# A change to a kernel

A Trainium2 kernel in raw Bass. Each change is traced through the code before it is run; then its result is given, and at the end why.

## The inputs

From the reference program:

~~~python
kernel_name = 'mk_recurrent_d1_jaxref_r8_d2db1f'
~~~

The reference program's inputs, by name, type and shape:

~~~text
L0_attn_hidden_states: float32 [2, 1024, 512]
L0_attn_w_attn: float32 [512, 1536]
L0_attn_b_attn: float32 [1536]
L0_attn_w_proj: float32 [512, 512]
L0_attn_b_proj: float32 [512]
L0_ffn_gate: float32 [8, 16]
L0_ffn_kernel: float32 [512, 512]
L0_ffn_bias: float32 [512]
L0_ffn_lora_A: float32 [16, 32, 512]
L0_ffn_lora_B: float32 [16, 512, 32]
L0_ffn_lora_A_shared: float32 [32, 512]
L0_ffn_lora_B_shared: float32 [512, 32]
~~~

## The kernel

This version passes the check below. Parts that the changes do not touch are left out, as marked.

~~~python
from contextlib import ExitStack
import concourse.bass as bass
from concourse import mybir
F32 = mybir.dt.float32
BF16 = mybir.dt.bfloat16
F16 = mybir.dt.float16
I32 = mybir.dt.int32
ALU = mybir.AluOpType
AX = mybir.AxisListType
ACT = mybir.ActivationFunctionType
P = 128
BATCH, SEQ, HID = 2, 1024, 512
TOK = BATCH * SEQ
HEADS = 32
HD = HID // HEADS
KT = HID // P
HG = 4
DT_HEADS = P // HD
DTS = HEADS // DT_HEADS
STEPS = 4
CH = 512
CHUNKS = SEQ // CH
QT = SEQ // P
CT = CH // P
PIECES = 3
HALF = 64
PAIRS = HG // 2
PROD = 3 * HD
ALIBI0 = PROD
NEGMAX0 = PROD + PIECES
ROWS_MAX = NEGMAX0
ROWS_ALL = NEGMAX0 + 2
Q_PIECES = [0, 0, 1]
K_PIECES = [0, 1, 0]
STACKED = 16 * 2 * (2 * len(Q_PIECES) + 1)
NEGROWS = 16 * 2
NEG_UNIT = 2.0 ** 6
TWICE = {1.0: float.fromhex('0x1.0078p-7'), NEG_UNIT: float.fromhex('0x1.00a8p+41')}
QK_TOP = 2.0 ** 7
QK_CAP = 2.0
SCALE = 1.0 / HD
NEG = -3.0e38
EPS = 1e-5
HALVES = 2
PASSES = [(0, 0), (0, 1), (1, 0)]
X_SCALE = 2.0 ** 11
W_SCALE = 2.0 ** 14
EXPONENT = 0x7F800000
SMALLEST = 1e-18
VC = 2 * HD
LORAS, RANK, GROUPS = 16, 32, 8
GTOK = TOK // GROUPS
NR = LORAS * RANK
RC = 2 * RANK
UNITS = [(c, kb) for c in range(CHUNKS) for kb in range(CT * (c + 1))]
NU = len(UNITS)
SLOTS = 8
ROW = [t % 2 * (QT // 2) + t // 2 for t in range(QT)]
def slots(t, at):
    return ROW[t] * SLOTS + at
FILLS = [(((4, 0, 4),), slots(4, 0)), (((0, 0, 1), (2, 0, 3)), slots(0, 7)), (((5, 0, 4),), slots(5, 2)),
         (((1, 0, 2), (3, 0, 2)), slots(1, 6)), (((6, 0, 4),), slots(6, 3)), (((4, 4, 1), (6, 4, 3)), slots(4, 7)),
         (((7, 0, 4),), slots(7, 0)), (((3, 2, 2), (5, 4, 2)), slots(3, 6)), (((7, 4, 4),), slots(7, 4))]
MAXES = [(2 * pair + half, f) for pair in range(PAIRS) for f in range(len(FILLS)) for half in range(2)]
NM = len(MAXES)
PER_UNIT = NM // NU
HALF_U, HALF_M = NU // 2, NM // 2
RING, GATE_RING = 3, 4
QUARTER = CH // 2
PER_FFN = 4
GATE_ORDER = [4 * i + t for i in range(TOK // P // 4) for t in (0, 2, 1, 3)]
FIRST_MAXES = [(0, i) for i in range(NM)] + [(1, i) for i in range(HALF_M)]
PARTS = [(dt, b, 0, CHUNKS, DT_HEADS) for dt in range(DTS) for b in range(BATCH)][:-1]\
    + [(DTS - 1, BATCH - 1, 1, 1, HG), (DTS - 1, BATCH - 1, 0, 1, DT_HEADS)]
LAST = len(PARTS) - 1
ROUND_ODD = LAST - 1
LINKS = 3
NT = TOK // P
QK_AT = (3, 7)
NEG_AT = -(-NM // PER_FFN)
INVERSE_AT, NORMAL_AT = (CT, 2), (7, 5)
LAST_AT = {ROUND_ODD: (1, 5), LAST: (6, 9)}
WP_AT = 13
AHEAD, BY_ACT, BUFFERS = 14, 9, 5
THIRDS = range(KT - 1)
def firsts(i):
    return [(i, k) for k in THIRDS]
PROJ_AT = {(1, 0): firsts(0), (1, 2): firsts(1), (1, 4): firsts(2), (1, 6): firsts(3),
           (2, 0): firsts(4), (2, 2): firsts(5), (2, 4): firsts(6), (2, 6): firsts(7), (2, 8): firsts(8),
           (2, 9): [(0, 3)], (2, 10): [(1, 3)], (2, 11): [(2, 3)], (3, 0): [(3, 3)]}
for n in range(1, 10, 2):
    i = 9 + n // 2
    PROJ_AT[3, n], PROJ_AT[3, n + 1] = firsts(i)[:2], firsts(i)[2:]
for i in range(4, QT):
    PROJ_AT[3, 2 * (i - 3)].append((i, KT - 1))
ADD_ORDER = (*range(10), 14, 10, 15, 11, 12, 13)
END_POOL = (8, 9, 10, 11, 13)
def added_with(i):
    return ADD_ORDER.index(i) + 1
FILL = {0: ("qk", 0), 2: ("qk", 1), 4: ("qk", 2), 6: ("qk", 3), 7: ("neg",), 8: ("v",), 10: ("v",)}
WEIGHTS_AT = 3
EMPTY = {n + 1: what for n, what in FILL.items()}
def width(n):
    c, kb = UNITS[n]
    return CH - max(0, kb - CT * c) * P
def diagonal(n):
    c, kb = UNITS[n]
    return kb >= CT * c
def count_of(n):
    return 2 * PER_UNIT // 3 * (1 + n % 2)
def maxes_of(n, near, far):
    at = sum(map(count_of, range(n % HALF_U)))
    if n < HALF_U:
        return [(1, HALF_M + at + i) for i in range(0, count_of(n), 2)] if near else []
    return [(2, at + i) for i in range(0, count_of(n), 2)] if far else []
def rows_of(half, n):
    return slice(half * HALF, half * HALF + n)
class Plan:
    def __init__(self, trip, u):
        last = trip == DTS - 1
        after = STEPS - 1 - u if last else STEPS
        self.near, self.far = after >= 1, after >= 2
        self.qk = after >= 3
        self.v = {8: (6 + u, 1)} if trip == 0 and u < 2 else {8: (4 * (u % 2), 2), 10: (4 * (u % 2) + 2, 2)} if after >= 2 else {}
        self.neg = after >= 1
class Tally:
    def __init__(self, n=0):
        self.n = n
    def add(self, k=1):
        self.n += k
        return self.n
def attention_and_gate(nc, x, w_qk, w_v, b_qk, b_v, w_proj, b_proj, gate, w_ffn, b_ffn, lora_a, lora_b,
                       lora_as, lora_bs, ident_d, ident16_d, identb_d, mask_d, maskb_d, alibi_d, pick_d, ones_d, out):
    ctx = ExitStack()
    with ctx:
        def sb(name, shape, dt):
            return ctx.enter_context(nc.sbuf_tensor(name, shape, dt))
        def sem(name):
            return ctx.enter_context(nc.semaphore(name))
        sums_d = nc.dram_tensor("sums_d", [HEADS, TOK], F32, kind="Internal").ap()
        inv_d = nc.dram_tensor("inv_d", [HEADS, TOK], F32, kind="Internal").ap()
        alibi16_d = nc.dram_tensor("alibi16_d", [HEADS // HG, 2, PIECES, PAIRS * SEQ], F16, kind="Internal").ap()
        g_d = nc.dram_tensor("g_d", [TOK, HID], F32, kind="Internal").ap()
        xs = sb("xs", [P, HALVES, KT, TOK], F16)
        att = sb("att", [P, KT, TOK], F32)
        qks = [sb(f"qks{i}", [P, 2, PAIRS, SEQ], F16) for i in range(STEPS)]
        sc = [sb(f"sc{i}", [P, 2 * PAIRS, SEQ], F16) for i in range(STEPS)]
        va = [sb(f"va{b}", [P, QT, DT_HEADS, VC], F32) for b in range(BATCH)]
        probs = [sb(f"probs{i}", [P, HG, CH], F32) for i in range(3)]
# ... lines 150 to 158 left out
        inverse_p = sb("inverse_p", [P, 6], F32)
        scale = sb("scale", [P, 6], F32)
        back = sb("back", [P, 6], F32)
        back_proj = sb("back_proj", [P, 1], F32)
        bvs = sb("bvs", [P, KT], F32)
        ratio = sb("ratio", [P, 1], F32)
        ident16 = sb("ident16", [P, P], F16)
# ... lines 166 to 194 left out
        def pb(name, shape):
            return ctx.enter_context(nc.psum_tensor(name, shape, F32))
# ... lines 197 to 262 left out
        s_invb = sem("s_invb")
        s_am = sem("s_am")
        s_as = sem("s_as")
# ... lines 266 to 289 left out
        def f32view(t):
            return t[:, :, :].rearrange("p a b -> p (a b)").bitcast(F32)
        def q_of(u, half, rows, pair, lo, hi):
            return qks[u][rows_of(half, rows), 0, pair, lo:hi]
        def k_of(u, half, rows, pair, lo, hi):
            return qks[u][rows_of(half, rows), 1, pair, lo:hi]
# ... lines 296 to 321 left out
        invb = [f32view(sc[0])[:, b * SEQ:(b + 1) * SEQ] for b in range(BATCH)]
# ... lines 323 to 335 left out
        def dt_of(trip, ahead):
            return trip + ahead // STEPS
        def part_before(trip, u):
            return 2 * trip + u // 2 - 1 if u % 2 == 0 and (trip or u) else None
        def pieces_at(p):
            dt, b, c, chunks, _ = PARTS[p]
            t = invb[b][:, c * CH:(c + chunks) * CH].rearrange("p (c n) -> p c n", n=CH)
            return t, atp[:, dt, b, c:c + chunks, 0, :], atp[:, dt, b, c:c + chunks, 1, :], bvs[:, dt:dt + 1]
        def tile_of(t, i):
            return t[i // 4][:, i % 4, :]
        def repeated(a, at, n):
            return bass.AP(tensor=a.tensor, offset=a.offset, ap=[*a.ap[:at], [0, n], *a.ap[at:]])
        max_banks, misc_banks, scale_banks = [], [], []
        miscs_of_vector = []
        ahead_banks, last_banks = {}, {}
        def row(a):
            return bass.AP(tensor=a.tensor, offset=a.offset, ap=[[0, P], [1, HID]])
        @block.sync
        def _(sp):
            def load_x(i, lo, hi, sem):
                sp.dma_start(xin[i][:, lo:hi, :],
                             x[(4 * i + lo) * P:(4 * i + hi) * P, :].rearrange("(t p) d -> p t d", p=P)).then_inc(sem, 16)
            def load_wqk(g, dt):
                sp.dma_start(wqk[g][:, :, :], w_qk[bass.ds(dt * 2 + g, 1)].rearrange("g (k p) n -> p (g k) n", p=P))\
                  .then_inc(s_w[g], 16)
                sp.dma_start(bqk[g][:, :], b_qk[bass.ds(dt * 2 + g, 1)].rearrange("g p -> p g"),
                             allow_slow_non_contiguous=True).then_inc(s_w[g], 16)
            def load_wv(dt):
                sp.dma_start(wv[:, :, :], w_v.rearrange("(k p) n -> p k n", p=P)[:, :, bass.ds(dt * P, P)])\
                  .then_inc(s_wv, 16)
# ... lines 366 to 368 left out
            sp.dma_start(ident16[:, :], ident16_d).then_inc(s_ident, 16)
            sp.dma_start(watt[:, 0:4 * SEQ], w_qk.rearrange("g (k a) n -> (g k) (a n)", k=P // (2 * DTS))).then_inc(s_watt[0], 16)
            sp.dma_start(watt[:, 4 * SEQ:6 * SEQ], w_v.rearrange("(p a) n -> p (a n)", p=P)).then_inc(s_watt[1], 16)
            sp.dma_start(bqk_all[:, :], b_qk).then_inc(s_bqk, 16)
            load_x(1, 0, 4, s_x[1])
            sp.dma_start(alibi_in, alibi_d.rearrange("g a (h n) -> (g a h) n", n=SEQ)).then_inc(s_alibi, 16)
            load_wqk(0, 0)
            load_wv(0)
# ... lines 377 to 415 left out
            def neg_rows(trip, ahead):
                u = ahead % STEPS
                negs.add()
                sp.wait_ge(s_negT, negs.n)
                for half in range(2):
                    to, src = half * HALF + NEGMAX0, half * HALVES * PAIRS * QT
                    sp.dma_start(qks[u][to:to + HALVES, 0, :, :],
                                 negmaxT[src:src + HALVES * PAIRS * QT, :]).then_inc(s_negrows, 16)
            def store_raw(trip, u, c):
                accs.add()
                dt = dt_of(trip, u)
                g, b = u % 2, u // 2
                sp.wait_ge(s_acc_free, accs.n + 1)
                at = b * SEQ + c * CH
                sp.dma_start(att[g * 64:(g + 1) * 64, bass.ds(dt, 1), at:at + CH],
                             raw[c][0:P:2, :]).then_inc(s_raw[c], 16)
                sp.dma_start(sums_d[bass.ds(dt * DT_HEADS + g * HG, HG), at:at + CH],
                             raw[c][1:P:VC, :]).then_inc(s_raw[c], 16)
            sp.wait_ge(s_unit, 1)
# ... lines 435 to 454 left out
            vs.add(4)
            for c in range(CHUNKS):
                sp.sem_inc(s_raw[c], 32)
            def stretches(t, p):
                dt, b, c, chunks, heads = PARTS[p]
                at = b * SEQ + c * CH
                return t[dt * DT_HEADS:dt * DT_HEADS + heads, at:at + chunks * CH]\
                    .rearrange("h (a n) -> h a n", n=32 * chunks)
            def sums_in(p):
                dt, b, c, chunks, heads = PARTS[p]
                for k in range(c, c + chunks):
                    sp.wait_ge(s_raw[k], 32 * (1 + STEPS * dt + 2 * b + heads // HG))
                sp.dma_start(sums[p], stretches(sums_d, p)).then_inc(s_sums, 16)
            def store_inverses(p):
                sp.wait_ge(s_inv, p + 1)
                sp.dma_start(stretches(inv_d, p), inv[p]).then_inc(s_invst, 16)
            def inverses(p):
                sp.wait_ge(s_invst, 16 * (p + 1))
                dt, b, c, chunks, heads = PARTS[p]
                if dt:
                    sp.wait_ge(s_athi, 2 * (dt - 1) + b + 1)
                    sp.wait_ge(s_atlo, 2 * (dt - 1) + b + 1)
                src = inv_d[dt * DT_HEADS:dt * DT_HEADS + heads, b * SEQ + c * CH:b * SEQ + (c + chunks) * CH]
                sp.dma_start(invb[b][0:heads * HD, c * CH:(c + chunks) * CH],
                             bass.AP(tensor=src.tensor, offset=src.offset,
                                     ap=[[TOK, heads], [0, HD], [1, chunks * CH]])).then_inc(s_invb, 16)
            def load_four(to, src, i):
                sp.dma_start(to[i], src[i * 4 * P:(i + 1) * 4 * P, :].rearrange("(t p) d -> p t d", p=P)).then_inc(s_xg[i], 16)
            def outputs(lo, hi):
                for i in range(lo, hi):
                    pooled = sum(j <= i for j in END_POOL)
                    if i in END_POOL:
                        sp.wait_ge(s_res_pool, pooled)
                    else:
                        sp.wait_ge(s_res, i + 1 - pooled)
                    sp.dma_start(out[i * P:(i + 1) * P, :], xt[i // 4][:, i % 4, :]).then_inc(s_out, 16)
            def early_loads(trip, u):
                if trip < DTS - 1 and u < 2:
                    load_wqk(u, trip + 1)
                if trip < DTS - 1 and u == 2:
                    sp.wait_ge(s_wlo, 4 + 3 * trip)
                    load_wv(trip + 1)
            def step(trip, u, last):
                plan = Plan(trip, u)
                p = part_before(trip, u)
                vs.add(len(plan.v))
                if p is not None:
                    sums_in(p)
                if last and u == 2:
# ... lines 504 to 517 left out
                store_raw(trip, u, 0)
                if p is not None and not (last and u == 2):
                    store_inverses(p)
                    inverses(p)
                if plan.neg:
                    neg_rows(trip, u + 1)
                def next_weights():
                    early_loads(trip + (u + 1) // STEPS, (u + 1) % STEPS)
# ... lines 526 to 554 left out
        def _(pe):
# ... lines 556 to 569 left out
            def in_row(n, i):
                pe.wait_ge(s_col, 2 * i + 1)
                pe.transpose(at_all[i][0:n, 0:P], largest[:, 0:n], ident[:, :]).then_inc(s_row, 1)
            def on_all(n, i):
                pe.wait_ge(s_col, 2 * i + 2)
                pe.matmul(at_all[i][:, P:P + n], onesf[0:n, :], diag[0:n, 0:n], start=True, stop=True).then_inc(s_row, 1)
            def lora_prep(between):
                uses = Tally()
                def bank():
                    if uses.n >= 4:
                        pe.wait_ge(s_le, uses.n - 3)
                    uses.add()
                    return ring[(uses.n - 1) % 4]
# ... lines 583 to 625 left out
            def next_bank(banks, freed, tally, again=False):
                bank = turn.n % banks_now.n
                if users[bank]:
                    before, count = users[bank]
                    pe.wait_ge(before, count)
                banks.append(bank)
                users[bank] = (freed, tally.add())
                if not again:
                    turn.add()
                return fillp[bank]
            at_part = []
            def misc_bank(first, freed, tally, again=False):
                if first:
                    at_part[:] = [next_bank(misc_banks, freed, tally, again)]
                return at_part[0]
# ... lines 641 to 667 left out
            def max_pair(trip, ahead, i):
                u = ahead % STEPS
                h, f = MAXES[i]
                pair = h // 2
                if i == 0:
                    stacked.add(STACKED)
                    pe.wait_ge(s_stack, stacked.n)
                to = [next_bank(max_banks, s_mx_free, maxed) for half in range(2)]
                runs, _ = FILLS[f]
                at = 0
                for t, first, segments in runs:
                    w = segments * P
                    own = first + segments - 1 == t
                    last = at + w == CH
                    for half in range(2):
                        m = pe.matmul(to[half][:, at:at + w], q_of(u, half, ROWS_MAX, pair, t * P, (t + 1) * P),
                                      k_of(u, half, ROWS_MAX, pair, first * P, first * P + w), start=True,
                                      stop=not own)
                        if last and not own:
                            m.then_inc(s_mx, 1)
                    at += w
                    if own:
                        for e in range(2):
                            lo = at - P + e * HALF
                            for half in range(2):
                                rows = rows_of(half, HALF)
                                m = pe.matmul(to[half][:, lo:lo + HALF], maskb[rows, e, :],
                                              identb[rows, e, e * HALF:(e + 1) * HALF], start=False, stop=(e == 1))
                                if last and e == 1:
                                    m.then_inc(s_mx, 1)
            def neg_part(trip, again=False):
                bank = misc_bank(True, s_negT, negTs, again)
                negd.add()
                pe.wait_ge(s_neg, negd.n)
                m = pe.matmul(bank[0:HALVES * HG * QT, 0:P],
                              negmax[:, :, :, :].rearrange("p a b t -> p (a b t)"),
                              ident16[:, :], start=True, stop=True)
                m.then_inc(s_misc, 1)
# ... lines 706 to 725 left out
            def pv_part(trip, u, n):
# ... lines 727 to 731 left out
                if kb == 0:
                    chunks.add()
                    pe.wait_ge(s_acc_free, chunks.n)
                for h in range(HG):
                    m = pe.matmul(accp[VC * h:VC * (h + 1), CH - w:CH], va[b][:, kb, g * HG + h, :],
# ... lines 737 to 740 left out
            def qk_all(ahead, c):
                for k in range(KT):
                    qk_part(0, ahead, c * CH, CH, k)
            def v_all(half):
                for t in range(4):
                    v_part(0, 0, 4 * half, t, 4)
# ... lines 747 to 779 left out
            for i in range(NT):
# ... lines 781 to 793 left out
                if i % 2:
                    for n in (i - 1, i):
                        g, at = GATE_ORDER[n] // 2, GATE_ORDER[n] % 2 * P
                        rows = rows_of(g % 2, RC)
                        pe.matmul(ring[n % 4], axT[rows, g // 2 * GTOK + at:g // 2 * GTOK + at + P], bcat[rows, g // 2, :],
                                  start=False, stop=True).then_inc(s_ff, 1)
                if i in QK_AT:
                    qk_all(2, QK_AT.index(i))
# ... lines 802 to 819 left out
            def fill(trip, u, n, plan, part):
                what, *at = FILL.get(n, ("",))
                if what == "qk" and plan.qk and part < 2:
                    for k in range(KT // 2 * part, KT // 2 * (part + 1)):
                        qk_part(trip, u + 3, at[0] * QUARTER, QUARTER, k)
                if what == "v" and n in plan.v and part < plan.v[n][1]:
                    v_part(trip, (u // 2 + 1) % 2, plan.v[n][0], part, plan.v[n][1])
                if what == "neg" and plan.neg and part == 2:
                    neg_part(trip, not plan.far)
            def projected(i, k):
                to = (ahead_banks if i < AHEAD and k < KT - 1 else last_banks)[i]
                b, c = i // QT, i % QT // CT
                at = i % CT * P
                first = KT - 1 if i < AHEAD and k == KT - 1 else 0
                last = KT - 2 if i < AHEAD and k < KT - 1 else KT - 1
                for wa, xa in PASSES:
                    m = pe.matmul(to[:, :], atp[:, k, b, c, xa, at:at + P], wpp[wa][:, k, :],
                                  start=(k == first and (wa, xa) == PASSES[0]),
                                  stop=(k == last and (wa, xa) == PASSES[-1]))
# ... lines 839 to 842 left out
            def split_parts(n):
                pe.wait_ge(s_athi, n)
                pe.wait_ge(s_atlo, n)
# ... lines 846 to 856 left out
                    ahead_banks[i] = next_bank([], s_part_dve, Tally(i - BY_ACT))
                elif k == KT - 1:
                    last_banks[i] = next_bank([], s_y, Tally(i))
                projected(i, k)
            def step(trip, u, last):
                plan = Plan(trip, u)
                for n in range(NU):
                    todo = maxes_of(n, plan.near, plan.far)
                    def scores(pair):
                        if n < NU - 1:
                            score_part(trip, u, n + 1, pair)
                        elif plan.neg:
                            score_part(trip, (u + 1) % STEPS, 0, pair)
                    def maxes():
                        if todo:
                            ahead, i = todo.pop(0)
                            max_pair(trip, u + ahead, i)
                    scores(0)
                    if n % 2:
                        maxes()
                    fill(trip, u, n, plan, 0)
                    fill(trip, u, n, plan, 1)
                    if last:
                        for i, k in PROJ_AT.get((u, n), ()):
                            in_ring(i, k)
                    scores(1)
                    if n % 2 == 0:
                        maxes()
                    pv_part(trip, u, n)
                    maxes()
                    fill(trip, u, n, plan, 2)
            for trip in range(DTS - 1):
                for u in range(STEPS):
                    step(trip, u, False)
            for u in range(STEPS):
                step(DTS - 1, u, True)
            def all_of(*parts):
                for i, k in parts:
                    projected(i, k)
            split_parts(2 * DTS)
            for i in (8, 9):
                in_ring(i, KT - 1)
            pe.wait_ge(s_acc_free, chunks.n + 1)
            for t in range(CT):
                m = pe.matmul(accp[:, t * HG:(t + 1) * HG], raw[CHUNKS - 1][:, t * P:(t + 1) * P], ident[:, 1:P:VC],
                              start=True, stop=True)
            m.then_inc(s_sel, 1)
            in_ring(10, KT - 1)
# ... lines 905 to 908 left out
            pe.wait_ge(s_selinv, 2)
            for t in range(CT):
                m = pe.matmul(accp[HALF:P, t * P:(t + 1) * P], inv_rows[:, t, :], ident[:, :], start=True, stop=True)
            m.then_inc(s_spread, 1)
            all_of(*firsts(14), (15, 0))
# ... lines 914 to 919 left out
        def _(act):
            def roots(i):
                act.wait_ge(s_var, i + 1)
                act.activation(std[:, :], meanvar[:, :, 1], ACT.Sqrt, scale=1 / X_SCALE ** 2).then_inc(s_std, 1)
            def first_pieces(i):
                for t in range(4):
                    act.wait_ge(s_xn, 4 * i + t + 1)
                    act.activation(xp[i][:, 0, t, :], xin[i][:, t, :], ACT.Copy).then_inc(s_xhi, 1)
            scalings = Tally()
            def weights_out(trip, pieces_t, whole, weight_scale, s, count):
                flat = whole[:, :, :].rearrange("p k n -> p (k n)")
                act.wait_ge(s, count)
                act.activation(flat, flat, ACT.Identity, scale=weight_scale).then_inc(s_wscaled, 1)
                scalings.add()
                act.wait_ge(s_wscaled, scalings.n)
                act.activation(pieces_t[:, 0].rearrange("p k n -> p (k n)"), flat, ACT.Copy).then_inc(s_whi, 1)
            def gates():
                act.wait_ge(s_lora, 16 * 9)
                for block in range(P // RANK):
                    rows = slice(block * RANK, (block + 1) * RANK)
                    m = act.activation(gatep[rows, :].rearrange("p (k g) -> p k g", g=GROUPS),
                                       gateall[rows, :].rearrange("p (g k b) -> p k g b", k=KT, b=P // RANK)[:, :, :, block],
                                       ACT.Copy)
                m.then_inc(s_gsel, 1)
            def transposed(i, then=None):
                for t in range(4):
                    if t == 2 and then:
                        then()
                    n = 4 * i + t
                    act.wait_ge(s_xt, n + 1)
                    act.activation(xs[:, :, :, n * P:(n + 1) * P].rearrange("p a k n -> p (a k) n"),
                                   ring[n % 4].bitcast(F16).rearrange("p (b m) -> p b m", m=P), ACT.Copy)\
                       .then_inc(s_xte, 1)
# ... lines 953 to 957 left out
            def misc_full(trip):
                miscs.add()
                act.wait_ge(s_misc, miscs.n)
                return fillp[misc_banks[miscs.n - 1]]
            def qk_out(trip, ahead, lo, n):
                g = ahead % 2
                if lo == 0 and splits.n:
                    act.wait_ge(s_lo, splits.n)
                bank = misc_full(trip)
                act.activation(qk[:, lo:lo + n], bank[:, 0:n], ACT.Identity, bias=bqk[g][:, 0:1], scale=qk_back[:, 0:1])\
                   .then_inc(s_hi, 1)
                if lo + n == SEQ:
                    splits.add(CHUNKS)
            def v_out(trip, b, tt, n):
                bank = misc_full(trip)
                act.activation(va[b][:, tt:tt + n, :, :].rearrange("p t h (d e) -> p (t h d) e", e=2)[:, :, 0],
                               bank[:, 0:n * P], ACT.Identity, scale=back[:, 1:2]).then_inc(s_v, 1)
            def neg_out(trip):
                bank = misc_full(trip)
                if negs.n:
                    act.wait_ge(s_negrows, negs.n)
                act.activation(negmaxT[:, :], bank[0:HALVES * HG * QT, 0:P], ACT.Copy).then_inc(s_negT, 1)
                negs.add(NEGROWS)
# ... lines 981 to 983 left out
            def wqk_out(trip, g):
                wloads[g].add(32)
                weights_out(trip, wqks[g], wqk[g], scale[:, 1:2], s_w[g], wloads[g].n)
                scaled = bqk[g][:, 0:1]
                act.activation(scaled, scaled, ACT.Copy, scale=qk_scale[:, 0:1]).then_inc(s_bscaled, 1)
                bscales.add()
                act.wait_ge(s_bscaled, bscales.n)
            def wv_out(trip):
                vloads.add(16)
                weights_out(trip, wvs, wv, scale[:, 1:2], s_wv, vloads.n)
# ... lines 994 to 1017 left out
            for i in range(4):
                act.wait_ge(s_ax, i + 1)
                act.activation(axT[:, i * GTOK:(i + 1) * GTOK], ring[i][:, 0:GTOK], ACT.Identity,
                               scale=ratio[:, :]).then_inc(s_axe, 1)
            act.sem_inc(s_exp, 2)
            for i in range(NT):
# ... lines 1024 to 1034 left out
            def empty(trip, u, n, plan):
                what, *at = EMPTY.get(n, ("",))
                if what == "qk" and plan.qk:
                    qk_out(trip, u + 3, at[0] * QUARTER, QUARTER)
                if what == "neg" and plan.neg:
                    neg_out(trip)
                if what == "v" and n - 1 in plan.v:
                    v_out(trip, (u // 2 + 1) % 2, *plan.v[n - 1])
            def part_out(i):
                act.wait_ge(s_ahead, i + 1)
                if i >= BUFFERS:
                    act.wait_ge(s_added, added_with(i - BUFFERS))
                act.activation(ahead_t[i % BUFFERS], ahead_banks[i][:, :], ACT.Identity, scale=back_proj[:, 0:1])\
                   .then_inc(s_part_act, 1)
            def step(trip, u, last):
                plan = Plan(trip, u)
                for n in range(NU):
# ... lines 1052 to 1054 left out
                    for pair in range(2):
# ... lines 1056 to 1058 left out
                        act.activation(buf[:, 2 * pair:2 * pair + 2, 0:w], stp[i % 2][:, :, 0:w], ACT.Exp,
                                       scale=exp_scale[:, 0:1]).then_inc(s_exp, 1)
                        if pair == 0 and n == WEIGHTS_AT and not last and u < 2:
                            wqk_out(trip, u)
# ... lines 1063 to 1078 left out
            for u in range(STEPS):
                step(DTS - 1, u, True)
            act.wait_ge(s_am, LAST + 2)
            t, hi, lo, bias = pieces_at(ROUND_ODD)
            act.activation(hi, t, ACT.Identity, bias=bias).then_inc(s_endhi, 1)
        @block.vector
        def _(dve):
            larges = Tally()
            def link_large():
                larges.add()
                dve.wait_ge(s_large, larges.n)
            def largest_to(col, t, parts=P):
                dve.tensor_reduce(largest[0:parts, col:col + 1], t, AX.X, ALU.max, apply_absolute_value=True)\
                   .then_inc(s_large, 1)
                link_large()
            def over_all(n, i, meanwhile=lambda half: None):
                dve.sem_inc(s_col, 1)
                meanwhile(0)
                over_row(n, i)
                meanwhile(1)
                dve.wait_ge(s_row, 2 * i + 2)
            def over_row(n, i):
                dve.wait_ge(s_row, 2 * i + 1)
                dve.tensor_reduce(largest[0:n, 7:8], at_all[i][0:n, 0:P], AX.X, ALU.max).then_inc(s_large, 1)
                link_large()
                dve.tensor_scalar(diag[0:n, 0:n], ident[0:n, 0:n], largest[0:n, 7:8], None, ALU.mult).then_inc(s_col, 1)
# ... lines 1105 to 1139 left out
            def moments(i, tiles):
                for t in tiles:
                    if t == 0:
                        dve.wait_ge(s_x[i], 16)
                    if i == 0 and t == 2:
                        dve.wait_ge(s_x[4], 16)
                    dve.bn_stats(stats[:, t, :], xin[i][:, t, :]).then_inc(s_stats, 1)
# ... lines 1147 to 1202 left out
            def bank():
                uses.add()
                dve.wait_ge(s_lp, uses.n)
                return ring[(uses.n - 1) % 4]
            def pieces_of(to_hi, to_lo, what, hi_again):
                dve.tensor_scalar(to_hi, what, scale[:, 3:4], None, ALU.mult).then_inc(s_large, 1)
                link_large()
                return dve.scalar_tensor_tensor(out=to_lo, in0=what, scalar=scale[:, 3:4], in1=hi_again,
                                                op0=ALU.mult, op1=ALU.subtract)
# ... lines 1212 to 1231 left out
            def max_part(trip, i):
                h, f = MAXES[i]
                bank = fillp[max_banks[maxed.n]]
                maxed.add()
                dve.wait_ge(s_mx, maxed.n)
                at = (h % 2 * PAIRS + h // 2) * QT * SLOTS + FILLS[f][1]
                dve.tensor_reduce(tops[:, at:at + CT], bank[:, :].rearrange("p (s n) -> p s n", n=P), AX.X, ALU.max)\
                   .then_inc(s_mx_free, 1)
            def neg_part(trip, link):
                if link == 0:
                    dve.wait_ge(s_mx_free, maxed.n)
                    if negs.n:
                        dve.wait_ge(s_negT, negs.n)
                    negs.add()
                    rows = tops[:, :].rearrange("p (h r t s) -> p h r t s", h=HG, r=2, s=SLOTS)
                    for r in range(2):
                        ins = dve.tensor_reduce(top[:, :].rearrange("p (h t r) -> p h t r", h=HG, r=2)[:, :, :, r],
                                                rows[:, :, r], AX.X, ALU.max)
                else:
                    dve.wait_ge(s_top, links.n)
                both = [t[:, :].rearrange("p (a b) -> p a b", a=2) for t in (top,)]\
                    + [negmax[:, :, a * PAIRS:(a + 1) * PAIRS, :].rearrange("p a b c -> p a (b c)") for a in range(HALVES)]
                if link == 1:
                    ins = dve.tensor_scalar(both[1], both[0], -1 / NEG_UNIT, None, ALU.mult)
                if link < LINKS - 1:
                    ins.then_inc(s_top, 1)
                    links.add()
                else:
                    dve.scalar_tensor_tensor(out=both[2], in0=both[0], scalar=-1 / NEG_UNIT, in1=both[1],
                                             op0=ALU.mult, op1=ALU.subtract).then_inc(s_neg, 1)
            def acc_out(trip, c):
                pvs.add(CT * (c + 1))
                dve.wait_ge(s_pv, pvs.n + 3)
                if c == 0:
                    rawd.add(32)
                dve.wait_ge(s_raw[c], rawd.n)
                dve.tensor_copy(raw[c][:, :], accp[:, :]).then_inc(s_acc_free, 1)
# ... lines 1269 to 1271 left out
            def z_out(i):
                dve.wait_ge(s_ff, i + 1)
                if i >= 2:
                    dve.wait_ge(s_g, i - 1)
                dve.scalar_tensor_tensor(out=z_t[i % 2][:, :], in0=ring[i % 4], scalar=back[:, 2:3], in1=bfb[:, :],
                                         op0=ALU.mult, op1=ALU.add).then_inc(s_z, 1)
            for i in range(NT):
                for j in range(PER_FFN):
                    if todo:
                        max_part(0, todo.pop(0)[1])
                    if len(todo) == len(FIRST_MAXES) - NM and not negs.n:
                        for link in range(LINKS):
                            neg_part(0, link)
# ... lines 1285 to 1299 left out
            dve.sem_inc(s_acc_free, 1)
            dve.wait_ge(s_bound, 1)
            scales(5, 6)
            dve.wait_ge(s_scale, 3)
            dve.tensor_scalar(back_proj[:, :], power[:, 4:5], power[:, 5:6], 1 / W_SCALE ** 2, ALU.mult, ALU.mult)\
                .then_inc(s_large, 1)
            link_large()
            for (tt, n), count in zip(((0, CT), (CT, 2)), miscs_of_vector):
                dve.wait_ge(s_misc, count)
                dve.tensor_scalar(va[1][:, tt:tt + n, :, :].rearrange("p t h (d e) -> p (t h d) e", e=2)[:, :, 0],
                                  fillp[misc_banks[count - 1]][:, 0:n * P], back[:, 1:2], None, ALU.mult).then_inc(s_v, 1)
            dve.wait_ge(s_g, NT)
            def step(trip, u, last):
                plan = Plan(trip, u)
                for n in range(NU):
                    if n == CT:
                        acc_out(trip, 0)
                    todo = maxes_of(n, plan.near, plan.far)
                    for j in range(count_of(n)):
                        if plan.neg and n == HALF_U:
                            for link in (0, 1) if j == 0 else (2,) if j == 1 else ():
                                neg_part(trip, link)
                        if todo:
                            max_part(trip, todo[j // 2][1] + j % 2)
                    p = part_before(trip, u)
                    if p is not None and n == INVERSE_AT[last and u == 2]:
                        inverse(p)
                    if p is not None and n == NORMAL_AT[last and u == 2]:
                        normalise(p)
                    if last and u == 3:
                        for p, (first, second) in LAST_AT.items():
                            if n == first:
                                inverse(p)
                            if n == second:
                                normalise(p)
                    if last:
                        for i, k in PROJ_AT.get((u, n), ()):
                            if k == KT - 1:
                                proj_out(i)
                            if k == KT - 2 and i >= BY_ACT:
                                part_out(i)
                acc_out(trip, 1)
            def inverse(p):
                dve.wait_ge(s_sums, 16 * (p + 1))
                dve.reciprocal(inv[p], sums[p]).then_inc(s_inv, 1)
            def normalise(p):
                dt, b, c, chunks, heads = PARTS[p]
                part = slice(c * CH, (c + chunks) * CH)
                rows = slice(0, heads * HD)
                dve.wait_ge(s_invb, 16 * (p + 1))
                to = invb[b][rows, part]
                dve.scalar_tensor_tensor(out=to, in0=att[rows, dt, b * SEQ + part.start:b * SEQ + part.stop],
                                         scalar=scale[rows, 4:5], in1=to, op0=ALU.mult, op1=ALU.mult).then_inc(s_am, 1)
            def part_out(i):
                dve.wait_ge(s_ahead, i + 1)
                dve.wait_ge(s_added, added_with(i - BUFFERS))
                dve.scalar_tensor_tensor(out=ahead_t[i % BUFFERS], in0=ahead_banks[i][:, :], scalar=back_proj[:, 0:1],
                                         in1=bfb[:, :], op0=ALU.mult, op1=ALU.add).then_inc(s_part_dve, 1)
            def proj_y(i):
                dve.wait_ge(s_op, i + 1)
                y = tile_of(gt, i)
                dve.wait_ge(s_added, added_with(i))
                dve.scalar_tensor_tensor(out=y, in0=last_banks[i][:, :], scalar=back_proj[:, 0:1], in1=y,
                                         op0=ALU.mult, op1=ALU.mult).then_inc(s_y, 1)
            def proj_add(i):
                dve.wait_ge(s_y, i + 1)
                dve.tensor_tensor(tile_of(xt, i), tile_of(gt, i), tile_of(xt, i), ALU.add).then_inc(s_res, 1)
            def proj_out(i):
                proj_y(i)
                if i not in END_POOL:
                    proj_add(i)
            for trip in range(DTS - 1):
# ... lines 1372 to 1377 left out
            dve.wait_ge(s_sel, 1)
            dve.reciprocal(inv_end[:, :], accp[:, 0:CT * HG]).then_inc(s_selinv, 1)
            dve.wait_ge(s_selinv, 1)
            dve.tensor_copy(inv_rows[:, :, :].rearrange("p t (h d) -> p (t h) d", d=HD), repeated(inv_end[:, :], 2, HD))\
# ... lines 1382 to 1386 left out
            dve.scalar_tensor_tensor(out=invb[BATCH - 1][half, CH:SEQ], in0=att[half, DTS - 1, at:at + CH],
                                     scalar=scale[half, 4:5], in1=accp[half, :], op0=ALU.mult, op1=ALU.mult).then_inc(s_am, 1)
            proj_y(11)
            t, hi, lo, bias = pieces_at(ROUND_ODD)
# ... lines 1391 to 1395 left out
        def _(pool):
            hi = Tally()
            mids = Tally()
            stacked = Tally()
            def split(trip, fills):
                for c in range(CHUNKS):
                    part = slice(c * CH, (c + 1) * CH)
                    hi.add(fills)
                    pool.wait_ge(s_hi, hi.n)
                    if c == 0 and stacked.n:
                        pool.wait_ge(s_stack, stacked.n)
                    pool.tensor_copy(pieces[:, 0, part], qk[:, part]).then_inc(s_mid, 1)
                    mids.add()
                    pool.wait_ge(s_mid, mids.n)
                    pool.tensor_tensor(pieces[:, 1, part], qk[:, part], pieces[:, 0, part], ALU.subtract).then_inc(s_lo, 1)
                stacked.add(STACKED)
            his = Tally()
            def last_pieces(i):
                for t in range(4):
                    pool.wait_ge(s_xhi, 4 * i + t + 1)
                    pool.tensor_tensor(xp[i][:, 1, t, :], xin[i][:, t, :], xp[i][:, 0, t, :], ALU.subtract)\
                        .then_inc(s_xlo, 1)
            def weights_split(trip, pieces_t, whole):
                his.add()
                pool.wait_ge(s_whi, his.n)
                flat = [t.rearrange("p k n -> p (k n)") for t in (whole[:, :, :], pieces_t[:, 0], pieces_t[:, 1])]
                pool.tensor_tensor(flat[2], flat[0], flat[1], ALU.subtract).then_inc(s_wlo, 1)
            def constant_rows(u):
                for a, value in enumerate((1.0, NEG_UNIT)):
                    words = qks[u][:, a, :, :].rearrange("p h n -> p (h n)").bitcast(F32)
                    pool.memset(words, TWICE[value]).then_inc(s_ones, 1)
            def lora_picks():
                pool.wait_ge(s_gsel, 1)
                pool.wait_ge(s_xlo, NT)
                pool.tensor_tensor(gsel.rearrange("p (g r) -> p g r", r=RANK), repeated(pick, 1, KT * GROUPS),
                                   repeated(gatep, 2, RANK), ALU.mult).then_inc(s_gsel, 1)
            pool.memset(va[0][:, :, :, :].rearrange("p t h (d e) -> p (t h d) e", e=2)[:, :, 1], 1.0).then_inc(s_fixed, 1)
            pool.memset(tops[:, :], NEG).then_inc(s_fixed, 1)
            constant_rows(0)
            constant_rows(1)
            last_pieces(0)
            weights_split(0, wqks[0], wqk[0])
            weights_split(0, wvs, wv)
            last_pieces(1)
            weights_split(0, wqks[1], wqk[1])
            last_pieces(2)
            last_pieces(3)
            lora_picks()
            split(0, 1)
            weights_split(0, wfs, wf)
            pool.wait_ge(s_xt, NT)
            constant_rows(2)
            constant_rows(3)
            split(0, 1)
            split(0, 1)
            parts = Tally()
            def pieces_of_part(p):
                dt, b, c, chunks, _ = PARTS[p]
                parts.add()
                pool.wait_ge(s_am, p + 1)
                t = invb[b][:, c * CH:(c + chunks) * CH]
                pool.tensor_scalar(t, t, bvs[:, dt:dt + 1], None, ALU.add).then_inc(s_as, 1)
                pool.wait_ge(s_as, parts.n)
                by_chunk = t.rearrange("p (c n) -> p c n", n=CH)
                hi, lo = (atp[:, dt, b, c:c + chunks, a, :] for a in range(HALVES))
                pool.tensor_copy(hi, by_chunk).then_inc(s_athi, 1)
                pool.wait_ge(s_athi, parts.n)
                pool.tensor_tensor(lo, by_chunk, hi, ALU.subtract).then_inc(s_atlo, 1)
            steps = Tally()
            def link_step():
                steps.add()
                pool.wait_ge(s_steps, steps.n)
            def add_ahead(i):
                t, g, to = ahead_t[i % BUFFERS], tile_of(gt, i), tile_of(xt, i)
                if i in (0, 4, 8, 14):
                    pool.wait_ge(s_xg[i // 4], 32)
                if i == 0:
                    pool.wait_ge(s_bp, 16)
                if i < BY_ACT:
                    pool.wait_ge(s_part_act, i + 1)
                    pool.tensor_tensor(t, t, bfb[:, :], ALU.add).then_inc(s_steps, 1)
                    link_step()
                    pool.tensor_tensor(t, t, g, ALU.mult).then_inc(s_steps, 1)
                elif i < AHEAD:
                    pool.wait_ge(s_part_dve, i + 1 - BY_ACT)
                    pool.tensor_tensor(t, t, g, ALU.mult).then_inc(s_steps, 1)
                else:
                    pool.wait_ge(s_added, added_with(i - BUFFERS))
                    pool.tensor_tensor(t, bfb[:, :], g, ALU.mult).then_inc(s_steps, 1)
                link_step()
                pool.tensor_tensor(to, to, t, ALU.add).then_inc(s_added, 1)
            def split_proj():
                whole, hi, lo = (t.rearrange("p k o -> p (k o)") for t in (wp, *wpp))
                pool.wait_ge(s_scale, 3)
                pool.tensor_scalar(whole, whole, scale[:, 5:6], None, ALU.mult).then_inc(s_wps, 1)
                pool.wait_ge(s_wps, 1)
                pool.tensor_copy(hi, whole).then_inc(s_wphi, 1)
                pool.wait_ge(s_wphi, 1)
                pool.tensor_tensor(lo, whole, hi, ALU.subtract).then_inc(s_wpp, 1)
            def step(trip, u, last):
                if not last and u < 2:
                    weights_split(trip, wqks[u], wqk[u])
                if not last and u == 2:
                    weights_split(trip, wvs, wv)
                if Plan(trip, u).qk:
                    split(trip, 2)
                if trip == 0 and u == 0:
                    split_proj()
                if last and u == 2:
                    add_ahead(4)
                if part_before(trip, u) is not None:
                    pieces_of_part(part_before(trip, u))
                if last and u:
                    for i in ((0, 1, 2, 3), (5, 6, 7, 8), (9, 14, 10, 15, 11))[u - 1]:
                        add_ahead(i)
            for trip in range(DTS - 1):
                for u in range(STEPS):
                    step(trip, u, False)
            for u in range(STEPS):
                step(DTS - 1, u, True)
            pieces_of_part(LAST)
            for i in (12, 13):
                add_ahead(i)
            for i in END_POOL:
                pool.wait_ge(s_y, i + 1)
                pool.tensor_tensor(tile_of(xt, i), tile_of(gt, i), tile_of(xt, i), ALU.add).then_inc(s_res_pool, 1)
_INS = ["L0_attn_hidden_states", "L0_attn_w_attn", "L0_attn_b_attn", "L0_attn_w_proj", "L0_attn_b_proj",
        "L0_ffn_gate", "L0_ffn_kernel", "L0_ffn_bias", "L0_ffn_lora_A", "L0_ffn_lora_B",
        "L0_ffn_lora_A_shared", "L0_ffn_lora_B_shared"]
def _constants():
# ... lines 1526 to 1531 left out
    slopes = (np.float32(2 ** (-2 ** (-(5 - 3)))) ** np.arange(1, HEADS + 1, dtype=np.float32)).astype(np.float32)
    term = (slopes[:, None] * np.arange(SEQ, dtype=np.float32)[None, :] / np.float32(SCALE)).astype(np.float32)
    parts = []
    for _ in range(PIECES):
        part = term.astype(bf)
        parts.append(part)
        term = term - part.astype(np.float32)
    alibi = np.stack(parts, 1).reshape(HEADS // HG, HG, PIECES, SEQ).transpose(0, 2, 1, 3)
    pick = np.tile(np.eye(RANK, dtype=np.float32), (P // RANK, 1))
    return {"c_ident": ident, "c_ident16": ident.astype(np.float16), "c_identb": ident.astype(bf), "c_mask": mask, "c_maskb": maskb,
            "c_alibi": np.ascontiguousarray(alibi.reshape(HEADS // HG, PIECES, HG * SEQ)), "c_pick": pick, "c_ones": np.ones((2 * PIECES, HG, SEQ), bf)}
def _by_group(w, b):
    import numpy as np
    w = w.reshape(HID, 3, HEADS // HG, HG, HD)
    b = b.reshape(3, HEADS // HG, HG, HD)
    return {"w_qk": np.ascontiguousarray(w[:, :2].transpose(2, 0, 1, 4, 3).reshape(HEADS // HG, HID, P)),
            "b_qk": np.ascontiguousarray(b[:2].transpose(1, 0, 3, 2).reshape(HEADS // HG, P)),
            "w_v": np.ascontiguousarray(w[:, 2].reshape(HID, HID)),
            "b_v": np.ascontiguousarray(b[2].reshape(KT, P).T)}
def kernel(**inputs):
# ... lines 1552 to 1559 left out
    args = {name: nc.dram_tensor(name, a.shape, mybir.dt.from_np(a.dtype), kind="ExternalInput").ap()
            for name, a in arrays.items()}
    out = nc.dram_tensor("out", [TOK, HID], F32, kind="ExternalOutput").ap()
# ... lines 1563 to 1569 left out
~~~

## The check

Each version is built for the chip and then run in the instruction-level simulator with its race detector on. The run must end, and the outputs must be finite and agree with the reference within bounds. A version can fail by a data race, a semaphore race, a deadlock, NaN or inf, wrong values, a read of memory that it has not written, or a refusal by the build. The simulator fills memory that was never written with NaN and refuses most reads of bytes that still belong to an earlier tile.

## Change 1, to the kernel above

~~~diff
--- before.py
+++ after.py
@@ -63,7 +63,6 @@
          (((7, 0, 4),), slots(7, 0)), (((3, 2, 2), (5, 4, 2)), slots(3, 6)), (((7, 4, 4),), slots(7, 4))]
 MAXES = [(2 * pair + half, f) for pair in range(PAIRS) for f in range(len(FILLS)) for half in range(2)]
 NM = len(MAXES)
-PER_UNIT = NM // NU
 HALF_U, HALF_M = NU // 2, NM // 2
 RING, GATE_RING = 3, 4
 QUARTER = CH // 2
@@ -78,7 +77,7 @@
 NT = TOK // P
 QK_AT = (3, 7)
 NEG_AT = -(-NM // PER_FFN)
-INVERSE_AT, NORMAL_AT = (CT, 2), (7, 5)
+INVERSE_AT, NORMAL_AT = (CT, 2), 5
 LAST_AT = {ROUND_ODD: (1, 5), LAST: (6, 9)}
 WP_AT = 13
 AHEAD, BY_ACT, BUFFERS = 14, 9, 5
@@ -106,13 +105,14 @@
 def diagonal(n):
     c, kb = UNITS[n]
     return kb >= CT * c
-def count_of(n):
-    return 2 * PER_UNIT // 3 * (1 + n % 2)
+PAIRS_OF = (1, 2, 1, 2, 1, 2, 1, 1, 2, 2, 1, 2)
 def maxes_of(n, near, far):
-    at = sum(map(count_of, range(n % HALF_U)))
-    if n < HALF_U:
-        return [(1, HALF_M + at + i) for i in range(0, count_of(n), 2)] if near else []
-    return [(2, at + i) for i in range(0, count_of(n), 2)] if far else []
+    half = n // HALF_U
+    at = 2 * sum(PAIRS_OF[half * HALF_U:n])
+    fills = range(at, at + 2 * PAIRS_OF[n], 2)
+    if half == 0:
+        return [(1, HALF_M + i) for i in fills] if near else []
+    return [(2, i) for i in fills] if far else []
 def rows_of(half, n):
     return slice(half * HALF, half * HALF + n)
 class Plan:
@@ -470,6 +470,8 @@
                 sp.dma_start(stretches(inv_d, p), inv[p]).then_inc(s_invst, 16)
             def inverses(p):
                 sp.wait_ge(s_invst, 16 * (p + 1))
+                if p:
+                    sp.wait_ge(s_am, p)
                 dt, b, c, chunks, heads = PARTS[p]
                 if dt:
                     sp.wait_ge(s_athi, 2 * (dt - 1) + b + 1)
@@ -872,7 +874,7 @@
                             ahead, i = todo.pop(0)
                             max_pair(trip, u + ahead, i)
                     scores(0)
-                    if n % 2:
+                    if n % 2 or PAIRS_OF[n] == 2:
                         maxes()
                     fill(trip, u, n, plan, 0)
                     fill(trip, u, n, plan, 1)
@@ -1315,7 +1317,7 @@
                     if n == CT:
                         acc_out(trip, 0)
                     todo = maxes_of(n, plan.near, plan.far)
-                    for j in range(count_of(n)):
+                    for j in range(2 * PAIRS_OF[n]):
                         if plan.neg and n == HALF_U:
                             for link in (0, 1) if j == 0 else (2,) if j == 1 else ():
                                 neg_part(trip, link)
@@ -1324,7 +1326,7 @@
                     p = part_before(trip, u)
                     if p is not None and n == INVERSE_AT[last and u == 2]:
                         inverse(p)
-                    if p is not None and n == NORMAL_AT[last and u == 2]:
+                    if last and u == 2 and n == NORMAL_AT:
                         normalise(p)
                     if last and u == 3:
                         for p, (first, second) in LAST_AT.items():
@@ -1449,12 +1451,20 @@
             split(0, 1)
             split(0, 1)
             parts = Tally()
-            def pieces_of_part(p):
+            def product_of_part(p):
+                dt, b, c, chunks, _ = PARTS[p]
+                pool.wait_ge(s_invb, 16 * (p + 1))
+                t, at = invb[b][:, c * CH:(c + chunks) * CH], b * SEQ + c * CH
+                pool.tensor_tensor(t, t, att[:, dt, at:at + chunks * CH], ALU.mult).then_inc(s_am, 1)
+            def pieces_of_part(p, scaled=True):
                 dt, b, c, chunks, _ = PARTS[p]
                 parts.add()
                 pool.wait_ge(s_am, p + 1)
                 t = invb[b][:, c * CH:(c + chunks) * CH]
-                pool.tensor_scalar(t, t, bvs[:, dt:dt + 1], None, ALU.add).then_inc(s_as, 1)
+                if scaled:
+                    pool.tensor_scalar(t, t, bvs[:, dt:dt + 1], None, ALU.add).then_inc(s_as, 1)
+                else:
+                    pool.tensor_scalar(t, t, scale[:, 4:5], bvs[:, dt:dt + 1], ALU.mult, ALU.add).then_inc(s_as, 1)
                 pool.wait_ge(s_as, parts.n)
                 by_chunk = t.rearrange("p (c n) -> p c n", n=CH)
                 hi, lo = (atp[:, dt, b, c:c + chunks, a, :] for a in range(HALVES))
@@ -1503,8 +1513,11 @@
                     split_proj()
                 if last and u == 2:
                     add_ahead(4)
-                if part_before(trip, u) is not None:
-                    pieces_of_part(part_before(trip, u))
+                p = part_before(trip, u)
+                if p is not None and not (last and u == 2):
+                    product_of_part(p)
+                if p is not None:
+                    pieces_of_part(p, last and u == 2)
                 if last and u:
                     for i in ((0, 1, 2, 3), (5, 6, 7, 8), (9, 14, 10, 15, 11))[u - 1]:
                         add_ahead(i)
~~~

### Trace

1. The diff, in order.
 - `PER_UNIT` and `count_of` go. `NORMAL_AT` becomes the integer 5.
 - `PAIRS_OF` gives the max pairs per unit. `maxes_of` is rewritten; it drives the `fillp` banks, `s_mx` and `s_mx_free`.
 - SP `inverses(p)` gains `sp.wait_ge(s_am, p)`.
 - The PE condition for the first `maxes()` changes, as does the DVE loop bound.
 - DVE normalises inside the step only for last, u == 2 (the u == 3 block stays).
 - Pool gains `product_of_part` (reads `att`, writes `invb`, increments `s_am`).
 - `pieces_of_part` gets a form that multiplies by `scale[:, 4:5]`. Pool `step` calls both.

2. Indices. UNITS has 4 + 8 = 12 entries, NM = 2·9·2 = 36, HALF_U = 6, HALF_M = 18. The first half of `PAIRS_OF` is 1,2,1,2,1,2 = 9 pairs, or 18 maxes. The second is 1,1,2,2,1,2 = 9 pairs, again 18. Near: n=0 gives 18, n=1 gives 20 and 22, n=5 gives 32 and 34. Far: n=6 gives 0, n=7 gives 2, n=8 gives 4 and 6, n=9 gives 8 and 10, n=10 gives 12, n=11 gives 14 and 16. All starts are even, matching MAXES, where the two halves are adjacent. Each index occurs once.

3. Does PE issue every pair in its unit? For n=7 (odd, one pair) the early call pops it and the last finds nothing. For n=8, `PAIRS_OF[8] == 2` adds an early call; the early call and the `n % 2 == 0` call pop both, and the last is empty. For n=10 the call before `pv_part` pops one. Nothing is dropped. DVE loops `2 * PAIRS_OF[n]` and uses `todo[j // 2]`; for n=8, j=0..3 gives 4,5,6,7. PE and DVE agree on order, so `max_banks[maxed.n]` still names the right bank.

4. Does the negation chain still fit? At n=6 DVE runs j = 0, 1, so links 0, 1 and 2 all run. Link 0 reads `tops` after all near maxes and before the far writes; link 1's `s_top` wait precedes the first far `max_part`. PE's `neg_part` in unit 7 waits on `s_neg` from DVE unit 6, which needs near maxes and units before it. Closed.

5. Can the new bank order deadlock? After the neg bank in unit 7, the allocations were v, two max, then unit 9's; now they are two max, v, two max. A small ring could want the neg bank inside unit 8. ACT frees it in `empty` at n=8, and unit 8's scores are issued by PE in unit 7 through `score_part(trip, u, n + 1, pair)`. The v bank of unit 8 has the same successors as before. Max banks are freed by DVE in matching order. `next_bank` waits on the recorded user, so reuse is guarded. `score_part` and parts of the ACT step are left out; no printed cycle appears.

6. Which parts move? `part_before` gives p=0 at (0,2), 1 at (1,0), up to 5 at (3,0) and 6 at (3,2). PARTS has 7 full parts plus 7 and 8. Pool multiplies 0..5; DVE keeps 6 at n=5 of (3,2) and 7, 8 through `LAST_AT`. DVE's end code makes the tenth `s_am` increment, agreeing with ACT's `LAST + 2` = 10.

7. Are Pool's inputs present? `att` is written by `store_raw` with `s_raw` increments. `sums_in(p)` waits `32 * (1 + STEPS * dt + 2 * b + 2)`, covering both stores' groups. Then come `s_sums`, DVE reciprocal, `s_inv`, store, `s_invst`, the broadcast DMA and `s_invb`. Pool waits `16 * (p + 1)` on `s_invb`, so `att` and `invb` are both ordered before the product.

8. Can `s_invb` be met by mixed DMA increments now that DVE does not hold the chain? `inverses(p)` waits `s_am >= p`, hence Pool's product p-1, which itself waited for `s_invb` 16·p. Thus DMA p starts after DMA p-1 has landed and been awaited. The Trainium skill's DMA page warns about two DMAs in flight on one semaphore; this line excludes it.

9. `s_am` now has two incrementing engines. Pool makes 1..6. DVE's seventh, for p=6, needs `s_invb` 112, whose DMA is issued after `sp.wait_ge(s_am, 6)` if the partly hidden branch calls `inverses(6)`, as part 6's `s_invb` count requires. Pool's wait for 7 and DVE's later increments are ordered. For p=7 SP waits 7 and for p=8 it waits 8; DVE normalises 7 at n=5 before `inverse(8)` at n=6, so both can be met.

10. Removed waits: DVE no longer waits `s_invb` for 0..5. Could `inverse(p)` overwrite `inv` while its store reads it? It waits `s_sums` 16(p+1), and SP issues `sums_in(p)` only after passing `s_invst` 16p in `inverses(p-1)`. `sums` reuse is likewise behind SP's `s_inv` wait. Any aliasing of these views is covered.

11. Reuse of `invb[b]`: for dt>0, SP waits `s_athi` and `s_atlo` at 2(dt-1)+b+1 = p-1 for full parts, covering part p-2, the earlier user of that batch. For p=7 it is 6, covering part 5. DVE's end write of the upper half of chunk 1 follows its own `s_invb` wait for part 7, so it also follows Pool's part 5.

12. Can SP's new wait block Pool's progress? At p=2, (1,2), SP wants product 1, done by Pool in (1,0) after `split` there, whose `s_hi` comes from ACT units up to 7 of (1,0). `invb` part 1 was issued in SP step (1,0). Everything needed lies two steps back, so there is no cycle. At p=6, product 5 sits in (3,0), likewise earlier.

13. Operands. The product takes two `[128, 1024]` fp32 SBUF inputs on Pool, no PSUM. `tensor_scalar` takes two `[P, 1]` fp32 scalars. `scale` column 4: Pool waited `s_scale` 3 in `split_proj` at (0,0), before p=0 at (0,2); DVE's third scaling is `scales(5, 6)`. The body of `scales` is left out, but column 4 is not in that last call and only earlier calls precede it. Pool waits its own `s_am` and `s_as` between dependent instructions.

14. Values: before, (att·scale)·inv + bias; now (inv·att)·scale + bias. The flag `last and u == 2` is true exactly for p=6, which DVE already scaled, and the final `pieces_of_part(LAST)` defaults to true. Each part is scaled once; only rounding shifts.

15. Weighing: no fault was found. The riskiest new access is Pool's read-modify-write of `invb` with two engines sharing `s_am`; it is closed by `sp.wait_ge(s_am, p)` together with Pool's `s_invb` wait. Remaining doubt lies in hidden aliases of `att` and the hidden SP lines. The forecast is a pass.

Verdict before the run: it passes the check (chance of passing: 87 in 100).

### Result

The version passed the check.

## Why change 1 passed

A near version failed with a semaphore race:

~~~text
SemaphoreRace: SP (I-563) increments semaphore 169:s_invb from 96 to 112 and is not ordered after Pool (I-12164)'s wait for it >= 96, which can be met by SP (I-521) (incremented it to 96) and also by this update: on hardware the wait may pass after either.
~~~

From that version to this one:

~~~diff
--- before.py
+++ after.py
@@ -471,4 +471,6 @@
             def inverses(p):
                 sp.wait_ge(s_invst, 16 * (p + 1))
+                if p:
+                    sp.wait_ge(s_am, p)
                 dt, b, c, chunks, heads = PARTS[p]
                 if dt:
~~~

Pool's `product_of_part(p)` now waits `s_invb` at `16 * (p + 1)`, while SP adds 16 per part from a separate chain: `sums_in`, DVE `inverse`, `store_inverses`, `inverses`.

In the earlier kernel DVE ran `normalise(p - 1)`, with its `s_invb` wait, before `inverse(p)` in its own program order. `s_inv` and `s_invst` therefore carried that wait to SP. The change removes `normalise` for parts 0 to 5 from DVE, and with it that protection.

The message names the gap: the increment from 96 to 112 is part 6, and Pool's wait for 96 is part 5. SP's older `s_athi` and `s_atlo` waits reach only 5 for part 6, which covers part 4.

With `sp.wait_ge(s_am, p)`, SP needs `s_am >= 6` first. Pool's sixth increment comes from `product_of_part(5)`, after its wait for 96, so the update to 112 can no longer meet that wait. The call that issues part 6's DMA is left out.

The deciding rule is the message's: an increment that could also satisfy an earlier wait, and that the wait did not count, must be ordered after that wait or after the increments that it counted. The Trainium skill's DMA page gives the chip reason: DMAs in flight on one semaphore can mix partial completions, so a full count does not prove one landed. No chip was run, and the simulator pass settles nothing about one.

The trace in hindsight. Step 8 decided it: `s_am >= p` implies product p-1, which had already waited for 16·p. The near version's message confirms this at p=6, with 96 as the wait and 112 as the update. Step 5 on bank order, step 9 on part 6's SP branch and step 13 on who fills `scale` column 4 rested partly on left-out lines. The pass settles, for the simulator, that the new max order neither deadlocks nor races and that Pool's inputs are written. Step 10 noted DVE's lost waits but looked only at `inv` and `sums`; it did not say that those waits had protected `s_invb`.

To carry over. When a semaphore's wait moves to another engine, check that the next DMA's increment is still ordered after that wait or after the increments that it counted, because the old order may have run through the first engine's program order. Check the tail steps separately, where other cross-engine waits drop out.
